# A change to a kernel

A Trainium2 kernel in raw Bass. Each change is traced through the code before it is run; then its result is given, and at the end why.

## The inputs

From the reference program:

~~~python
kernel_name = 'mk_gnn_preln_d2_gnn_r32_b4cbd6'
~~~

The reference program's inputs, by name, type and shape:

~~~text
x: float32 [50000, 256]
src: int32 [50000]
dst: int32 [50000]
edge_type_8: int32 [50000]
L0_gnn_weight: float32 [8, 256, 256]
L0_gnn_bias: float32 [256]
L1_gnn_W_self: float32 [256, 256]
L1_gnn_W_neigh: float32 [256, 256]
~~~

## The kernel

This version passes the check below. Parts that the changes do not touch are left out, as marked.

~~~python
import concourse.bass as bass
from concourse import mybir
from contextlib import ExitStack
F32 = mybir.dt.float32
F16 = mybir.dt.float16
I32 = mybir.dt.int32
ALU = mybir.AluOpType
ACT = mybir.ActivationFunctionType
P = 128
D = 256
KC = D // P
N = 50000
NE = 50000
R = 8
TOPK = 32
B = 4
BE = B * P
TILES = 392
NB = TILES // B
NBT = 106
SLOTS = NBT * B
COLS = 512
NPAD = TILES * P
SPARE = NPAD
ROWS = NPAD + BE
LOW = 2048
LOWBITS = 11
# ... lines 28 to 47 stand in the diff
        eng.wait_ge(sem, value)
class Steps:
    def __init__(self, sem, per):
        self.sem, self.per = sem, per
    def start(self, batch):
        self.base, self.k = batch * self.per, 0
    def mark(self, ins):
        ins.then_inc(self.sem, 1)
        self.k += 1
        assert self.k <= self.per
        return self.base + self.k
def graph_layers(nc, x, src, dst, etype, w_rel, bias, w_self, w_neigh, out):
    agg = nc.dram_tensor("agg", [ROWS, D], F32).ap()
    hs = nc.dram_tensor("hs", [NPAD, D], F32).ap()
    key0_rows = nc.dram_tensor("key0_rows", [SLOTS * P], F32).ap()
# ... lines 63 to 65 left out
    with ctx:
        def sb(name, shape, dt=F32):
            return ctx.enter_context(nc.sbuf_tensor(name, shape, dt))
        def sem(name):
            return ctx.enter_context(nc.semaphore(name))
        def pair(name):
            return [sem(f"{name}_even"), sem(f"{name}_odd")]
        bank = [ctx.enter_context(nc.psum_tensor(f"bank{i}", [P, 512], F32)) for i in range(8)]
        iota_i = sb("iota_i", [P, COLS], I32)
        iota_f = sb("iota_f", [P, COLS])
        iota_h = sb("iota_h", [P, COLS], F16)
        part_i = sb("part_i", [P, 1], I32)
        part_f = sb("part_f", [P, 1])
        spare_i = sb("spare_i", [P, B], I32)
        spare_f = sb("spare_f", [P, B])
        ident = sb("ident", [P, P])
# ... lines 82 to 90 stand in the diff
        raw = {n: sb(f"raw_{n}", [P, COLS // P, P], I32) for n in NAMES}
        rawf = {n: sb(f"rawf_{n}", [P, COLS // P, P]) for n in NAMES}
        tab = {n: sb(f"tab_{n}", [P, COLS]) for n in NAMES}
        lowrow = sb("lowrow", [P, COLS // P, P])
        src_i = sb("src_i", [P, COLS], I32)
# ... lines 96 to 105 stand in the diff
        pos = sb("pos", [P, COLS])
        tot = sb("tot", [P, R])
        cnt_i = sb("cnt_i", [P, R], I32)
        nbat = sb("nbat", [P, R])
        incl = sb("incl", [P, R])
        off = sb("off", [P, R])
        btype_f = sb("btype_f", [1, P])
        btype = sb("btype", [1, P], I32)
        key0 = sb("key0", [P, COLS])
# ... lines 115 to 124 stand in the diff
        h = two("h", [P, B, D])
        hT = two("hT", [P, KC, BE])
        msg = two("msg", [P, B * D])
        pick = [[sb(f"pick{p}{j}", [P, (j + 1) * P]) for j in range(B)] for p in range(2)]
        keyrow = two("keyrow", [P, BE])
        lowkey = two("lowkey", [P, BE])
        lowT = two("lowT", [P, BE], F16)
        gidx = two("gidx", [P, B], I32)
        sidx = two("sidx", [P, B], I32)
        keycol = two("keycol", [P, B])
        highcol = two("highcol", [P, B])
        seen = two("seen", [P, B])
        extra = two("extra", [P, B])
        stats = two("stats", [P, B, 6])
        mv = two("mv", [P, B, 2])
        std = two("std", [P, B])
        rstd = two("rstd", [P, B])
        shift = two("shift", [P, B])
        deg = two("deg", [P, B])
        agg_in = two("agg_in", [P, B, D])
        x2 = two("x2", [P, B, D])
# ... lines 146 to 151 stand in the diff
        consts = sem("consts")
        raw_in = sem("raw_in")
        weights_in = sem("weights_in")
        own = sem("own")
        dve_ready = sem("dve_ready")
# ... lines 157 to 169 stand in the diff
        stats0 = sem("stats0")
        var0 = sem("var0")
        std0 = sem("std0")
        recip0 = sem("recip0")
        rstd0 = sem("rstd0")
        col0 = sem("col0")
        h0 = sem("h0")
        pick0 = sem("pick0")
        hTmm0 = sem("hTmm0")
        hT0 = sem("hT0")
        msgmm0 = sem("msgmm0")
        msg0 = sem("msg0")
# ... lines 182 to 188 stand in the diff
        std_n = sem("std_n")
        recip_n = sem("recip_n")
        rstd_n = sem("rstd_n")
        h_n = sem("h_n")
        hTtr = sem("hTtr")
        hT_n = sem("hT_n")
        mm_n = sem("mm_n")
        neigh_n = sem("neigh_n")
        self_n = sem("self_n")
# ... lines 198 to 202 left out
        spare_set = sem("spare_set")
# ... lines 204 to 216 left out
        agg_halves = agg.rearrange("(s p r f) d -> s p r (f d)", s=2, p=P, f=2)
        passed = sem("passed")
        def wait_alone(eng, sem, value):
            eng.wait_ge(sem, value)
            eng.sem_inc(passed, 1)
        def edge0_over(eng):
            for q in range(2):
                eng.wait_ge(added0[q], 16 * B * (NBT // 2))
        def node_over(eng):
            for q in range(2):
                eng.wait_ge(y_stored[q], 16 * (NB // 2))
                eng.wait_ge(top_stored[q], 16 * (NB // 2))
        block = ctx.enter_context(nc.Block())
        @block.sync
        def _(sp):
            full = NE // P
            for name, a in zip(NAMES, (etype, src, dst)):
                sp.wait_ge(consts, 1)
                c3 = (COLS // P - 1) * P
                sp.dma_start(raw[name][:, 0:3, :],
                             a[0:c3 * P].rearrange("(c r p) -> r c p", r=P, p=P)).then_inc(raw_in, 16)
                sp.dma_start(raw[name][0:full - c3, 3, :],
# ... lines 239 to 255 stand in the diff
                sp.dma_start(v, tile[:, 0:whole, :]).then_inc(done, 16)
                sp.dma_start(dram[whole * P * P:tiles * P].rearrange("(r p) -> r p", p=P),
                             tile[0:tiles - whole * P, whole, :]).then_inc(done, 16)
            sp.wait_ge(rawf_done, 1)
            store_rows(key1_rows, rawf["dst"], TILES, key1_stored)
            store_rows(low1_rows, lowrow, TILES, key1_stored)
            sp.wait_ge(keyT_done, 1)
            store_rows(key0_rows, rawf["src"], SLOTS, key0_stored)
            sp.wait_ge(key0_stored, 32)
            def load_keys0(b, r, p):
# ... lines 266 to 272 stand in the diff
                last = isinstance(b, int) and b == NB - 1
                parts = (N - (NB - 1) * BE) // B if last else P
                rows = x[(NB - 1) * BE:N, :] if last else x[bass.ds(b * BE, BE), :]
                sp.dma_start(rows_in[p][0:parts, :, :].rearrange("p j d -> p (j d)"),
                             rows.rearrange("(p j) d -> p (j d)", j=B)).then_inc(loaded[p], 16)
                sp.dma_start(agg_in[p][:, :, :].rearrange("p j d -> p (j d)"),
                             agg[bass.ds(b * BE, BE), :].rearrange("(p j) d -> p (j d)", j=B)).then_inc(loaded[p], 16)
            def store_nodes(b, r, p):
                sp.wait_ge(y_n, b + 1)
                sp.dma_start(out[bass.ds(b * BE, BE), :].rearrange("(p j) d -> p (j d)", j=B),
                             msg[p][:, :]).then_inc(y_stored[p], 16)
# ... lines 284 to 290 stand in the diff
                wait_from(sp, pick1, b - 1, b, 2)
# ... lines 292 to 299 stand in the diff
        def _(pool):
            last = COLS // P - 1
# ... lines 302 to 308 stand in the diff
            nc.gpsimd.memset(upto[:, :], 1.0)
            nc.gpsimd.memset(eps[:, :], EPS)
# ... lines 311 to 317 stand in the diff
                                    base=-1, pattern=[[1, P]], channel_multiplier=-1)
            nc.gpsimd.affine_select(out=upto[:, BE - P:BE], in_=upto[:, BE - P:BE], compare_op=ALU.is_ge,
                                    fill=0.0, base=0, pattern=[[-1, P]], channel_multiplier=1)
            nc.gpsimd.iota(part_i[:, :], pattern=[[0, 1]], base=0, channel_multiplier=1)
            nc.gpsimd.iota(spare_i[:, :], pattern=[[P, B]], base=SPARE, channel_multiplier=1)
            nc.gpsimd.iota(iota_i[:, :], pattern=[[1, COLS]], base=0, channel_multiplier=0).then_inc(consts, 1)
            def gather0(b, r, p):
                wait_from(pool, h0, b - 1, b, 2)
                wait_alone(pool, staged0, b + 1)
                for j in range(B):
                    pool.indirect_dma_start(
                        out=rows_in[p][:, j, :], out_offset=None, in_=x[:, :],
                        in_offset=bass.IndirectOffsetOnAxis(ap=gidx[p][:, j:j + 1], axis=0),
                    ).then_inc(gathered0[p], 16)
            def add0(b, r, p):
                pool.wait_ge(msg0, b + 1)
                wait_from(pool, added0[1 - p], 16 * B * (r + p), b, 1)
                wait_alone(pool, sidx0, b + 1)
                for j in range(B):
                    pool.indirect_dma_start(
# ... lines 338 to 356 stand in the diff
                pool.wait_ge(self_n, b + 1)
                wait_from(pool, y_stored[p], 16 * r, b, 2)
# ... lines 359 to 367 stand in the diff
                for j in range(B):
                    pool.indirect_dma_start(
                        out=rows_in[p][:, j, :], out_offset=None, in_=hs[:, :],
                        in_offset=bass.IndirectOffsetOnAxis(ap=gidx[p][:, j:j + 1], axis=0),
                    ).then_inc(gathered1[p], 16)
            def add1(b, r, p):
                wait_from(pool, added1[1 - p], 16 * B * (r + p), b, 1)
                pool.wait_ge(msg1, b + 1)
                wait_alone(pool, sidx1, b + 1)
                for j in range(B):
                    pool.indirect_dma_start(
# ... lines 379 to 385 stand in the diff
            def link(ins):
                count[0] += 1
# ... lines 388 to 394 stand in the diff
            link(v.tensor_copy(spare_f[:, :], spare_i[:, :]))
            dve.wait_ge(raw_in, 16 * 9)
            for n in NAMES:
                link(v.tensor_copy(rawf[n][:, :, :], raw[n][:, :, :]))
            link(v.tensor_scalar(raw["type"][:, :, :], raw["dst"][:, :, :], P - 1, None, ALU.bitwise_and))
            link(v.tensor_copy(lowrow[:, :, :], raw["type"][:, :, :]))
            v.memset(key0[:, SLOTS:COLS], float(N)).then_inc(rawf_done, 1)
            for k, n in enumerate(NAMES):
                dve.wait_ge(pe_done, k + 1)
# ... lines 404 to 419 stand in the diff
                link(v.tensor_tensor_scan(scan[:, r, :], ones[:, 0:TILES], mask[:, :], 0.0, ALU.mult, ALU.add))
                link(v.tensor_copy(tot[:, r:r + 1], scan[:, r, TILES - 1:TILES]))
            v.memset(btype_f[:, :], 0.0).then_inc(dve_ready, 1)
            dve.wait_ge(pe_done, 4)
            before_me, total = bank[3][:, 0:R], bank[4][:, 0:R]
            link(v.tensor_scalar(cnt_i[:, :], total, float(BE - 1), None, ALU.add))
            link(v.tensor_scalar(cnt_i[:, :], cnt_i[:, :], 9, None, ALU.arith_shift_right))
            link(v.tensor_copy(nbat[:, :], cnt_i[:, :]))
            link(v.tensor_tensor_scan(incl[:, :], ones[:, 0:R], nbat[:, :], 0.0, ALU.mult, ALU.add))
            link(v.tensor_tensor(off[:, :], incl[:, :], nbat[:, :], ALU.subtract))
            link(v.scalar_tensor_tensor(off[:, :], off[:, :], float(BE), before_me, ALU.mult, ALU.add))
            for r in range(R):
                link(v.tensor_scalar(mask[:, :], tab["type"][:, 0:TILES], float(r), None, ALU.is_equal))
                link(v.scalar_tensor_tensor(tmp_f[:, 0:TILES], scan[:, r, :], off[:, r:r + 1], mask[:, :],
                                            ALU.add, ALU.mult))
# ... lines 435 to 460 stand in the diff
            link(v.tensor_scalar(dst_i[:, s], tmp_i[:, s], 31, None, ALU.bitwise_and))
            link(v.tensor_copy(tmp_f[:, s], dst_i[:, s]))
            v.memset(from0[:, SLOTS:COLS], 0)
            link(v.scalar_tensor_tensor(from0[:, s], tmp_f[:, s], float(LOW), m[1], ALU.mult, ALU.add))
            link(v.tensor_scalar(dst_i[:, s], tmp_i[:, s], 1023, 5, ALU.bitwise_and, ALU.arith_shift_right))
            link(v.tensor_copy(tmp_f[:, s], dst_i[:, s]))
            link(v.scalar_tensor_tensor(key0[:, s], tmp_f[:, s], float(LOW), m[0], ALU.mult, ALU.add))
            link(v.tensor_scalar(tmp_f[:, s], m[2], 0.5, float(N), ALU.is_lt, ALU.mult))
            link(v.tensor_tensor(key0[:, s], key0[:, s], tmp_f[:, s], ALU.add))
            t_ = slice(0, TILES)
            link(v.tensor_copy(tmp_i[:, t_], bank[3][:, t_]))
            link(v.tensor_scalar(dst_i[:, t_], tmp_i[:, t_], LOW - 1, None, ALU.bitwise_and))
            link(v.tensor_copy(deg_lo[:, :], dst_i[:, t_]))
            link(v.tensor_tensor(deg_hi[:, :], tmp_i[:, t_], deg_lo[:, :], ALU.subtract))
            v.tensor_copy(tmp_f[:, 0:1], key0[:, 0:1]).then_inc(dve_ready, 1)
            dve.wait_ge(pe_done, 5)
            v.tensor_copy(rawf["src"][:, :, :], bank[4][:, :].rearrange("p (c q) -> p c q", q=P)
                          ).then_inc(keyT_done, 1)
            def picks(p, done):
                for j in reversed(range(B)):
                    last = v.scalar_tensor_tensor(pick[p][j][:, :], keyrow[p][:, 0:(j + 1) * P],
                                                  keycol[p][:, j:j + 1], upto[:, (B - 1 - j) * P:BE],
                                                  ALU.is_equal, ALU.mult, accum_out=seen[p][:, j:j + 1])
                last.then_inc(done, 1)
            def targets(b, p, picked, extra_sem, done):
                dve.wait_ge(picked, b + 1)
                v.scalar_tensor_tensor(extra[p][:, :], seen[p][:, :], 1.5, spare_f[:, :], ALU.is_gt,
                                       ALU.mult).then_inc(extra_sem, 1)
                dve.wait_ge(extra_sem, b + 1)
                v.tensor_tensor(sidx[p][:, :], extra[p][:, :], keycol[p][:, :], ALU.max).then_inc(done, 1)
            def statistics(b, p, source, stats_sem, var_sem):
                for j in range(B):
                    last = v.bn_stats(stats[p][:, j, :], source[p][:, j, :])
                last.then_inc(stats_sem, 1)
                wait_alone(dve, stats_sem, b + 1)
                for j in range(B):
                    last = v.bn_aggr(mv[p][:, j, :], stats[p][:, j, :])
                last.then_inc(var_sem, 1)
            def scales(b, p, std_sem, recip_sem, done):
                dve.wait_ge(std_sem, b + 1)
                v.reciprocal(rstd[p][:, :], std[p][:, :]).then_inc(recip_sem, 1)
                dve.wait_ge(recip_sem, b + 1)
                v.scalar_tensor_tensor(shift[p][:, :], mv[p][:, :, 0], -1.0, rstd[p][:, :], ALU.mult,
                                       ALU.mult).then_inc(done, 1)
# ... lines 505 to 527 stand in the diff
                dve.wait_ge(x2_done, b + 1)
                statistics(b, p, x2, stats_n, var_n)
                scales(b, p, std_n, recip_n, rstd_n)
            def node_top(b, r, p):
                halves = [range(0, B // 2), range(B // 2, B)]
                ready = [None, None]
                steps.start(b)
# ... lines 535 to 541 stand in the diff
                            last = v.max(best[:, j, :], (work if k else neigh[p])[:, j, :])
                        ready[half] = steps.mark(last)
                    for half in range(2):
                        wait_alone(dve, topk_own, ready[half])
                        for j in halves[half]:
                            last = v.match_replace(work[:, j, :], best[:, j, :],
                                                   (work if k else neigh[p])[:, j, :], NEG)
                        ready[half] = steps.mark(last)
                wait_from(dve, top_stored[p], 16 * r, b, 2)
                for half in range(2):
                    dve.wait_ge(topk_own, ready[half])
                    for j in halves[half]:
# ... lines 554 to 560 stand in the diff
            degs = Steps(deg_own, 2)
            def edge1_front(b, r, p):
                wait_from(dve, sidx1, b - 1, b, 2)
                v.tensor_copy(highcol[p][:, :], node_high[:, bass.ds(b * B, B)])
                v.tensor_copy(keycol[p][:, :], tab["dst"][:, bass.ds(b * B, B)]).then_inc(col1, 1)
                dve.wait_ge(keys1_in[p], 32 * (r + 1))
                wait_from(dve, foldmm, 2 * b - 2, b, 2)
                v.tensor_scalar(lowT[p][:, :], lowkey[p][:, :], part_f[:, 0:1], None, ALU.is_equal)
                dve.wait_ge(col1, b + 1)
                picks(p, pick1)
            def edge1_back(b, r, p):
                dve.wait_ge(gathered1[p], 16 * B * (r + 1))
                v.tensor_copy(gidx[p][:, :], src_i[:, bass.ds(b * B + 2 * B, B)]).then_inc(staged1, 1)
                dve.wait_ge(degmm, b + 1)
                degs.start(b)
                for j in range(B):
                    last = v.scalar_tensor_tensor(junk[:, j, :], iota_f[:, 0:TILES], highcol[p][:, j:j + 1],
                                                  bank[j][:, 0:TILES], ALU.is_equal, ALU.mult,
                                                  accum_out=deg[p][:, j:j + 1])
                dve.wait_ge(deg_own, degs.mark(last))
                dve.wait_ge(deg_own, degs.mark(v.tensor_scalar_max(deg[p][:, :], deg[p][:, :], 1.0)))
                wait_from(dve, msg1, b - 1, b, 2)
# ... lines 583 to 589 stand in the diff
                act.wait_ge(var_sem, b + 1)
                nc.scalar.activation(std[p][:, :], mv[p][:, :, 1], ACT.Sqrt, bias=eps[:, 0:1]).then_inc(std_sem, 1)
                act.wait_ge(rstd_sem, b + 1)
                for j in range(B):
                    last = nc.scalar.activation(h[p][:, j, :], source[p][:, j, :], ACT.Relu,
                                                bias=shift[p][:, j:j + 1], scale=rstd[p][:, j:j + 1])
                last.then_inc(done, 1)
            def edge0_front(b, r, p):
                normalise(b, p, rows_in, var0, std0, rstd0, h0)
            def edge0_back(b, r, p):
                wait_from(act, added0[p], 16 * B * r, b, 2)
                for half in range(2):
# ... lines 602 to 608 stand in the diff
            def node_back(b, r, p):
                wait_from(act, top_n, b - 1, b, 2)
# ... lines 611 to 628 stand in the diff
                act.wait_ge(rdeg1, b + 1)
                for j in range(B):
                    if j % 2 == 0:
                        act.wait_ge(foldmm, 2 * b + j // 2 + 1)
                    last = nc.scalar.activation(msg[p][:, j * D:(j + 1) * D],
# ... lines 634 to 644 stand in the diff
                    last = nc.tensor.transpose(bank[k][:, c * P:(c + 1) * P], rawf[n][:, c, :], ident[:, :])
                last.then_inc(pe_done, 1)
# ... lines 647 to 666 stand in the diff
                pe.wait_ge(h0, b + 1)
                pe.wait_ge(pick0, b + 1)
                for c in range(KC):
                    for j in reversed(range(B)):
                        last = mm(bank[KC * p + c][:, 0:(j + 1) * P], h[p][:, j, c * P:(c + 1) * P],
                                  pick[p][j][:, :], start=(j == B - 1), stop=(j == 0))
                last.then_inc(hTmm0, 1)
            def edge0_product(b, r, p):
                rel = nc.tensor.value_load(btype[0:1, bass.ds(b, 1)], min_val=0, max_val=R - 1)
                pe.wait_ge(hT0, b + 1)
                for j in range(B):
                    for c in range(KC):
                        last = mm(bank[4 + 2 * p + j // 2][:, (j % 2) * D:(j % 2 + 1) * D],
                                  hT[p][:, c, j * P:(j + 1) * P],
                                  w0[:, bass.ds(rel, 1), c, :].rearrange("k r d -> k (r d)"),
# ... lines 682 to 688 stand in the diff
                for c in range(KC):
                    for j in range(B):
                        last = nc.tensor.transpose(bank[KC * p + c][:, j * P:(j + 1) * P],
                                                   h[p][:, j, c * P:(c + 1) * P], ident[:, :])
# ... lines 693 to 705 stand in the diff
                wait_from(pe, rdeg1, b, b, 1)
                for j in range(B):
                    mm(bank[j][:, 0:TILES], lowT[p][:, j * P:(j + 1) * P], deg_lo[:, :], start=True, stop=False)
                    last = mm(bank[j][:, 0:TILES], lowT[p][:, j * P:(j + 1) * P], deg_hi[:, :], start=False,
                              stop=True)
                last.then_inc(degmm, 1)
            def edge1_fold(b, r, p):
                pe.wait_ge(gathered1[p], 16 * B * (r + 1))
                wait_from(pe, msg1, b - 1, b, 2)
                for i in range(B):
                    for j in range(i, B):
                        last = mm(bank[4 + 2 * p + i // 2][:, (i % 2) * D:(i % 2 + 1) * D],
                                  pick[p][j][:, i * P:(i + 1) * P], rows_in[p][:, j, :],
# ... lines 719 to 725 stand in the diff
    import concourse.bacc as _bacc
    from concourse import mybir as _mybir
    from concourse.bass_utils import run_bass_kernel_spmd as _run
    nc = _bacc.Bacc("TRN2", target_bir_lowering=False, num_devices=1)
    arrays, args = {}, []
    for name in _INS:
        a = _np.ascontiguousarray(inputs[name])
        arrays[f"in_{name}"] = a
        args.append(nc.dram_tensor(f"in_{name}", a.shape, _mybir.dt.from_np(a.dtype), kind="ExternalInput").ap())
    args.append(nc.dram_tensor("out_rows", (ROWS, D), F32, kind="ExternalOutput").ap())
# ... lines 736 to 738 left out
~~~

## The check

Each version is built for the chip and then run in the instruction-level simulator with its race detector on. The run must end, and the outputs must be finite and agree with the reference within bounds. A version can fail by a data race, a semaphore race, a deadlock, NaN or inf, wrong values, a read of memory that it has not written, or a refusal by the build. The simulator fills memory that was never written with NaN and refuses most reads of bytes that still belong to an earlier tile.

## Change 1, to the kernel above

~~~diff
--- before.py
+++ after.py
@@ -28,20 +28,22 @@
 EPS = 1e-5
 NEG = -3.0e38
 assert TILES * P >= N and (NE + R * (BE - 1)) // BE <= NBT and NB % 2 == 0 and NBT % 2 == 0
-def pipeline(eng, nb, lag, head, tail):
-    first, last = 2 + lag, nb - 3 + lag % 2
-    def step(i, c):
-        for part, t in ((head, c), (tail, c - lag)):
+def pipeline(eng, nb, *parts):
+    deepest = max(lag for _, lag in parts)
+    first, last = 2 + deepest, nb - 3 + deepest % 2
+    def step(i, t):
+        for part, lag in parts:
+            b = t - lag
             if i is not None:
-                part(i * 2 + t, i + t // 2, t % 2)
-            elif 0 <= t < nb:
-                part(t, t // 2, t % 2)
+                part(i * 2 + b, i + b // 2, b % 2)
+            elif 0 <= b < nb:
+                part(b, b // 2, b % 2)
     for t in range(first):
         step(None, t)
     with eng.Fori(0, (last + 1 - first) // 2) as i:
         step(i, first)
         step(i, first + 1)
-    for t in range(last + 1, nb + lag):
+    for t in range(last + 1, nb + deepest):
         step(None, t)
 def wait_from(eng, sem, value, batch, first):
     if not isinstance(batch, int) or batch >= first:
@@ -82,9 +84,8 @@
         ones = sb("ones", [P, COLS])
         before = sb("before", [P, P])
         upto = sb("upto", [P, BE])
-        zeros = sb("zeros", [P, 4 * D])
         eps = sb("eps", [P, 1])
-        bias_sb = sb("bias_sb", [P, D])
+        bias2 = sb("bias2", [P, 2, D])
         w0 = sb("w0", [P, R, KC, D])
         w1 = sb("w1", [P, KC, 2 * D])
         NAMES = ("type", "src", "dst")
@@ -96,10 +97,10 @@
         dst_i = sb("dst_i", [P, COLS], I32)
         tmp_i = sb("tmp_i", [P, COLS], I32)
         tmp_f = sb("tmp_f", [P, COLS])
-        val = [sb(f"val{k}", [P, COLS]) for k in range(3)]
-        slot_tile = sb("slot_tile", [P, COLS])
-        slot_row = sb("slot_row", [P, COLS])
-        node_low = sb("node_low", [P, COLS])
+        SLOT_TILE, SLOT_ROW, LOW7, HIGH7, VALUES, FIELDS = 0, 1, 2, 3, 4, 7
+        fields = sb("fields", [P, COLS, FIELDS])
+        def field(k):
+            return fields[:, :, k]
         node_high = sb("node_high", [P, COLS])
         scan = sb("scan", [P, R, TILES])
         mask = sb("mask", [P, TILES])
@@ -115,10 +116,6 @@
         from0 = sb("from0", [P, COLS], I32)
         deg_lo = sb("deg_lo", [P, TILES], F16)
         deg_hi = sb("deg_hi", [P, TILES], F16)
-        one_tile = [sb(f"one_tile{p}", [P, SLOTS], F16) for p in range(2)]
-        one_row = [sb(f"one_row{p}", [P, 3, P], F16) for p in range(2)]
-        one_low = [sb(f"one_low{p}", [P, P], F16) for p in range(2)]
-        one_high = [sb(f"one_high{p}", [P, TILES], F16) for p in range(2)]
         def two(name, shape, dt=F32):
             return [sb(f"{name}{p}", shape, dt) for p in range(2)]
         rows_in = two("rows_in", [P, B, D])
@@ -146,6 +143,9 @@
         self_sb = two("self_sb", [P, B, D])
         neigh = two("neigh", [P, B, D])
         top = two("top", [P, B, D])
+        fields4 = two("fields4", [P, B, FIELDS])
+        one_tile, one_high, one_row, one_low = ([t[:, :, :].bitcast(F16) for t in pair_]
+                                                for pair_ in (x2, neigh, h, top))
         work = sb("work", [P, B, D])
         best = sb("best", [P, B, 8])
         junk = scan
@@ -157,13 +157,15 @@
         pe_done = sem("pe_done")
         rawf_done = sem("rawf_done")
         key1_stored = sem("key1_stored")
+        fields_done = sem("fields_done")
         hot = sem("hot")
         hot_used = sem("hot_used")
         keyT_done = sem("keyT_done")
         key0_stored = sem("key0_stored")
         btype_done = sem("btype_done")
         gathered0 = pair("gathered0")
-        agg_zeroed = sem("agg_zeroed")
+        bias_in = sem("bias_in")
+        agg_set = sem("agg_set")
         added0 = pair("added0")
         keys0_in = pair("keys0_in")
         staged0 = sem("staged0")
@@ -182,7 +184,7 @@
         extra0 = sem("extra0")
         sidx0 = sem("sidx0")
         loaded = pair("loaded")
-        pool_own = sem("pool_own")
+        relu_n = sem("relu_n")
         x2_done = sem("x2_done")
         stats_n = sem("stats_n")
         var_n = sem("var_n")
@@ -239,17 +241,19 @@
                              a[c3 * P:full * P].rearrange("(r p) -> r p", p=P)).then_inc(raw_in, 16)
                 sp.dma_start(raw[name][full - c3:full - c3 + 1, 3, 0:NE - full * P],
                              a[full * P:NE].rearrange("(r p) -> r p", r=1)).then_inc(raw_in, 16)
-            sp.wait_ge(consts, 2)
+            for k in range(2):
+                sp.dma_start(bias2[:, k, :], bias.unsqueeze(0).to_broadcast([P, D])).then_inc(bias_in, 16)
+            sp.wait_ge(bias_in, 32)
+            bias2_row = bias2[:, :, :].rearrange("p k d -> p (k d)")
             for s in range(2):
-                sp.dma_start(agg_halves[s].rearrange("p r f -> p r f"),
-                             zeros[:, 0:2 * D].unsqueeze(1).to_broadcast([P, ROWS // (4 * P), 2 * D])
-                             ).then_inc(agg_zeroed, 16)
-            sp.dma_start(out[SPARE:ROWS, :].rearrange("(p j) d -> p (j d)", j=B), zeros[:, :]).then_inc(spare_set, 16)
+                sp.dma_start(agg_halves[s], bias2_row.unsqueeze(1).to_broadcast([P, ROWS // (4 * P), 2 * D])
+                             ).then_inc(agg_set, 16)
+                sp.dma_start(out[SPARE + s * BE // 2:SPARE + (s + 1) * BE // 2, :].rearrange("(p k) d -> p (k d)", k=2),
+                             bias2_row).then_inc(spare_set, 16)
             for r in range(R):
                 sp.dma_start(w0[:, r, :, :], w_rel[r].rearrange("(c k) d -> k c d", c=KC)).then_inc(weights_in, 16)
             sp.dma_start(w1[:, :, 0:D], w_neigh.rearrange("(c k) d -> k c d", c=KC)).then_inc(weights_in, 16)
             sp.dma_start(w1[:, :, D:2 * D], w_self.rearrange("(c k) d -> k c d", c=KC)).then_inc(weights_in, 16)
-            sp.dma_start(bias_sb[:, :], bias.unsqueeze(0).to_broadcast([P, D])).then_inc(weights_in, 16)
             def store_rows(dram, tile, tiles, done):
                 whole = tiles // P
                 v = dram[0:whole * P * P].rearrange("(c r p) -> r c p", r=P, p=P)
@@ -266,7 +270,7 @@
                 wait_from(sp, pick0, b - 1, b, 2)
                 sp.dma_start(keyrow[p][:, :], key0_rows[bass.ds(b * BE, BE)].unsqueeze(0).to_broadcast([P, BE])
                              ).then_inc(keys0_in[p], 16)
-            pipeline(sp, NBT, 2, load_keys0, lambda b, r, p: None)
+            pipeline(sp, NBT, (load_keys0, 0))
             edge0_over(sp)
             def load_nodes(b, r, p):
                 wait_from(sp, x2_done, b - 1, b, 2)
@@ -284,7 +288,7 @@
                 sp.wait_ge(top_n, b + 1)
                 sp.dma_start(hs[bass.ds(b * BE, BE), :].rearrange("(p j) d -> p (j d)", j=B),
                              top[p][:, :, :].rearrange("p j d -> p (j d)")).then_inc(top_stored[p], 16)
-            pipeline(sp, NB, 2, load_nodes, store_nodes)
+            pipeline(sp, NB, (load_nodes, 0), (store_nodes, 3))
             node_over(sp)
             sp.wait_ge(key1_stored, 64)
             def load_keys1(b, r, p):
@@ -292,8 +296,8 @@
                 for tile, rows in ((keyrow, key1_rows), (lowkey, low1_rows)):
                     sp.dma_start(tile[p][:, :], rows[bass.ds(b * BE, BE)].unsqueeze(0).to_broadcast([P, BE])
                                  ).then_inc(keys1_in[p], 16)
-            pipeline(sp, NB, 2, load_keys1, lambda b, r, p: None)
-            sp.wait_ge(spare_set, 16)
+            pipeline(sp, NB, (load_keys1, 0))
+            sp.wait_ge(spare_set, 32)
             for q in range(2):
                 sp.wait_ge(added1[q], 16 * B * (NB // 2))
         @block.gpsimd
@@ -302,7 +306,6 @@
             nc.gpsimd.memset(raw["type"][:, last, :], R)
             nc.gpsimd.memset(raw["src"][:, last, :], 0)
             nc.gpsimd.memset(raw["dst"][:, last, :], N).then_inc(consts, 1)
-            nc.gpsimd.memset(zeros[:, :], 0.0).then_inc(consts, 1)
             nc.gpsimd.memset(ident[:, :], 0.0)
             nc.gpsimd.memset(ones[:, :], 1.0)
             nc.gpsimd.memset(before[:, :], 1.0)
@@ -311,7 +314,7 @@
             for q in range(2):
                 nc.gpsimd.memset(rows_in[q][:, :, :], 0.0)
             nc.gpsimd.memset(pos[:, :], 0.0).then_inc(consts, 1)
-            pool.wait_ge(consts, 3)
+            pool.wait_ge(consts, 2)
             nc.gpsimd.affine_select(out=ident[:, :], in_=ident[:, :], compare_op=ALU.not_equal, fill=1.0,
                                     base=0, pattern=[[-1, P]], channel_multiplier=1)
             nc.gpsimd.affine_select(out=before[:, :], in_=before[:, :], compare_op=ALU.is_ge, fill=0.0,
@@ -338,19 +341,13 @@
                         out=agg[:, :], out_offset=bass.IndirectOffsetOnAxis(ap=sidx[p][:, j:j + 1], axis=0),
                         in_=msg[p][:, j * D:(j + 1) * D], in_offset=None, compute_op=ALU.add,
                     ).then_inc(added0[p], 16)
-            pool.wait_ge(agg_zeroed, 32)
-            pipeline(pool, NBT, 2, gather0, add0)
+            pool.wait_ge(agg_set, 32)
+            pipeline(pool, NBT, (gather0, 0), (add0, 3))
             edge0_over(pool)
-            pool.wait_ge(weights_in, 16 * (R + 3))
-            own2 = Steps(pool_own, 2)
             def residual(b, r, p):
-                own2.start(b)
-                pool.wait_ge(loaded[p], 32 * (r + 1))
-                v = own2.mark(nc.gpsimd.tensor_tensor(agg_in[p][:, :, :], agg_in[p][:, :, :],
-                                                      bias_sb[:, :].unsqueeze(1).to_broadcast([P, B, D]), ALU.add))
-                wait_alone(pool, pool_own, v)
-                v = own2.mark(nc.gpsimd.tensor_scalar_max(agg_in[p][:, :, :], agg_in[p][:, :, :], 0.0))
-                pool.wait_ge(pool_own, v)
+                wait_alone(pool, loaded[p], 32 * (r + 1))
+                nc.gpsimd.tensor_scalar_max(agg_in[p][:, :, :], agg_in[p][:, :, :], 0.0).then_inc(relu_n, 1)
+                pool.wait_ge(relu_n, b + 1)
                 nc.gpsimd.tensor_tensor(x2[p][:, :, :], rows_in[p][:, :, :], agg_in[p][:, :, :],
                                         ALU.add).then_inc(x2_done, 1)
             def add_self(b, r, p):
@@ -359,9 +356,9 @@
                 pool.wait_ge(x2_done, b + 1)
                 nc.gpsimd.tensor_tensor(msg[p][:, :].rearrange("p (j d) -> p j d", j=B), x2[p][:, :, :],
                                         self_sb[p][:, :, :], ALU.add).then_inc(y_n, 1)
-            pipeline(pool, NB, 1, residual, add_self)
+            pipeline(pool, NB, (add_self, 2), (residual, 0))
             node_over(pool)
-            pool.wait_ge(spare_set, 16)
+            pool.wait_ge(spare_set, 32)
             def gather1(b, r, p):
                 wait_from(pool, foldmm, 2 * b - 2, b, 2)
                 wait_alone(pool, staged1, b + 1)
@@ -379,7 +376,7 @@
                         out=out[:, :], out_offset=bass.IndirectOffsetOnAxis(ap=sidx[p][:, j:j + 1], axis=0),
                         in_=msg[p][:, j * D:(j + 1) * D], in_offset=None, compute_op=ALU.add,
                     ).then_inc(added1[p], 16)
-            pipeline(pool, NB, 2, gather1, add1)
+            pipeline(pool, NB, (gather1, 0), (add1, 3))
         @block.vector
         def _(dve):
             count = [0]
@@ -388,7 +385,7 @@
                 ins.then_inc(own, 1)
                 dve.wait_ge(own, count[0])
             v = nc.vector
-            dve.wait_ge(consts, 4)
+            dve.wait_ge(consts, 3)
             v.tensor_copy(iota_f[:, :], iota_i[:, :])
             v.tensor_copy(iota_h[:, :], iota_i[:, :])
             v.tensor_copy(part_f[:, :], part_i[:, :])
@@ -404,16 +401,18 @@
                 link(v.tensor_copy(tab[n][:, :], bank[k][:, :]))
             v.tensor_copy(src_i[:, :], tab["src"][:, :])
             link(v.tensor_copy(dst_i[:, :], tab["dst"][:, :]))
-            for whole, table in ((src_i, val[0]), (dst_i, val[1])):
+            for whole, table in ((src_i, field(VALUES)), (dst_i, field(VALUES + 1))):
                 link(v.tensor_scalar(tmp_i[:, :], whole[:, :], LOW - 1, None, ALU.bitwise_and))
-                link(v.tensor_copy(table[:, :], tmp_i[:, :]))
+                link(v.tensor_copy(table, tmp_i[:, :]))
+            high_parts = field(VALUES + 2)
             link(v.tensor_scalar(tmp_i[:, :], src_i[:, :], LOWBITS, None, ALU.arith_shift_right))
-            link(v.tensor_scalar(val[2][:, :], tmp_i[:, :], 32.0, 1024.0, ALU.mult, ALU.add))
+            link(v.tensor_scalar(high_parts, tmp_i[:, :], 32.0, 1024.0, ALU.mult, ALU.add))
             link(v.tensor_scalar(tmp_i[:, :], dst_i[:, :], LOWBITS, None, ALU.arith_shift_right))
-            link(v.tensor_tensor(val[2][:, :], val[2][:, :], tmp_i[:, :], ALU.add))
+            link(v.tensor_tensor(high_parts, high_parts, tmp_i[:, :], ALU.add))
             link(v.tensor_scalar(tmp_i[:, :], dst_i[:, :], P - 1, None, ALU.bitwise_and))
-            link(v.tensor_copy(node_low[:, :], tmp_i[:, :]))
+            link(v.tensor_copy(field(LOW7), tmp_i[:, :]))
             link(v.tensor_scalar(tmp_i[:, :], dst_i[:, :], 7, None, ALU.arith_shift_right))
+            v.tensor_copy(field(HIGH7), tmp_i[:, :])
             link(v.tensor_copy(node_high[:, :], tmp_i[:, :]))
             for r in range(R):
                 link(v.tensor_scalar(mask[:, :], tab["type"][:, 0:TILES], float(r), None, ALU.is_equal))
@@ -435,26 +434,30 @@
                 link(v.tensor_tensor(pos[:, 0:TILES], pos[:, 0:TILES], tmp_f[:, 0:TILES], ALU.add))
             link(v.tensor_scalar(tmp_i[:, :], pos[:, :], -1.0, None, ALU.add))
             link(v.tensor_scalar(src_i[:, :], tmp_i[:, :], P - 1, None, ALU.bitwise_and))
-            link(v.tensor_copy(slot_row[:, :], src_i[:, :]))
+            link(v.tensor_copy(field(SLOT_ROW), src_i[:, :]))
             link(v.tensor_scalar(tmp_i[:, :], tmp_i[:, :], 7, None, ALU.arith_shift_right))
-            link(v.tensor_copy(slot_tile[:, :], tmp_i[:, :]))
+            link(v.tensor_copy(field(SLOT_TILE), tmp_i[:, :]))
             link(v.tensor_copy(src_i[:, :], tab["src"][:, :]))
             for r in range(R - 1):
                 link(v.scalar_tensor_tensor(btype_f[:, :], iota_f[0:1, 0:P], incl[0:1, r:r + 1], btype_f[:, :],
                                             ALU.is_ge, ALU.add))
             v.tensor_copy(btype[:, :], btype_f[:, :]).then_inc(btype_done, 1)
-            def one_hots(t, r, p):
-                wait_from(dve, hot_used, t - 1, t, 2)
-                col = bass.ds(t, 1)
-                v.tensor_scalar(one_tile[p][:, :], iota_h[:, 0:SLOTS], slot_tile[:, col], None, ALU.is_equal)
-                for k in range(3):
-                    v.tensor_scalar(one_row[p][:, k, :], iota_h[:, 0:P], slot_row[:, col], val[k][:, col],
-                                    ALU.is_equal, ALU.mult)
-                v.tensor_scalar(one_low[p][:, :], iota_h[:, 0:P], node_low[:, col], None, ALU.is_equal)
-                v.tensor_scalar(one_high[p][:, :], iota_h[:, 0:TILES], node_high[:, col], None,
-                                ALU.is_equal).then_inc(hot, 1)
-            pipeline(dve, TILES, 2, one_hots, lambda b, r, p: None)
-            dve.wait_ge(hot_used, TILES)
+            def one_hots(b, r, p):
+                wait_from(dve, hot_used, b - 1, b, 2)
+                v.tensor_copy(fields4[p][:, :, :], fields[:, bass.ds(b * B, B), :]).then_inc(fields_done, 1)
+                dve.wait_ge(fields_done, b + 1)
+                for j in range(B):
+                    f = [fields4[p][:, j, k:k + 1] for k in range(FIELDS)]
+                    v.tensor_scalar(one_tile[p][:, j, 0:SLOTS], iota_h[:, 0:SLOTS], f[SLOT_TILE], None, ALU.is_equal)
+                    for k in range(3):
+                        v.tensor_scalar(one_row[p][:, j, k * P:(k + 1) * P], iota_h[:, 0:P], f[SLOT_ROW],
+                                        f[VALUES + k], ALU.is_equal, ALU.mult)
+                    v.tensor_scalar(one_low[p][:, j, 0:P], iota_h[:, 0:P], f[LOW7], None, ALU.is_equal)
+                    last = v.tensor_scalar(one_high[p][:, j, 0:TILES], iota_h[:, 0:TILES], f[HIGH7], None,
+                                           ALU.is_equal)
+                last.then_inc(hot, 1)
+            pipeline(dve, NB, (one_hots, 0))
+            dve.wait_ge(hot_used, NB)
             m = [bank[k][:, 0:SLOTS] for k in range(3)]
             s = slice(0, SLOTS)
             link(v.tensor_copy(tmp_i[:, s], m[2]))
@@ -505,23 +508,24 @@
             for b in range(2):
                 v.tensor_copy(gidx[b][:, :], from0[:, b * B:(b + 1) * B]).then_inc(staged0, 1)
             def edge0_front(b, r, p):
-                dve.wait_ge(gathered0[p], 16 * B * (r + 1))
-                v.tensor_copy(gidx[p][:, :], from0[:, bass.ds(b * B + 2 * B, B)]).then_inc(staged0, 1)
                 wait_from(dve, sidx0, b - 1, b, 2)
                 v.tensor_copy(keycol[p][:, :], key0[:, bass.ds(b * B, B)]).then_inc(col0, 1)
-                statistics(b, p, rows_in, stats0, var0)
                 dve.wait_ge(keys0_in[p], 16 * (r + 1))
                 dve.wait_ge(col0, b + 1)
                 picks(p, pick0)
+                dve.wait_ge(gathered0[p], 16 * B * (r + 1))
+                v.tensor_copy(gidx[p][:, :], from0[:, bass.ds(b * B + 2 * B, B)]).then_inc(staged0, 1)
+                statistics(b, p, rows_in, stats0, var0)
                 scales(b, p, std0, recip0, rstd0)
             def edge0_back(b, r, p):
+                wait_from(dve, msgmm0, 2 * b - 2, b, 2)
                 dve.wait_ge(hTmm0, b + 1)
                 for c in range(KC):
                     last = v.tensor_copy(hT[p][:, c, :], bank[KC * p + c][:, :])
                 last.then_inc(hT0, 1)
                 wait_from(dve, added0[p], 16 * B * r, b, 2)
                 targets(b, p, pick0, extra0, sidx0)
-            pipeline(dve, NBT, 1, edge0_front, edge0_back)
+            pipeline(dve, NBT, (edge0_front, 0), (edge0_back, 1))
             edge0_over(dve)
             steps = Steps(topk_own, 2 * (TOPK // 8) * 2)
             def node_front(b, r, p):
@@ -535,7 +539,7 @@
                 for k in range(TOPK // 8):
                     for half in range(2):
                         if k == 0:
-                            wait_alone(dve, neigh_n, b * B + (half + 1) * (B // 2))
+                            wait_alone(dve, neigh_n, b + 1)
                         else:
                             wait_alone(dve, topk_own, ready[half])
                         for j in halves[half]:
@@ -554,7 +558,7 @@
                         last = v.scalar_tensor_tensor(top[p][:, j, :], work[:, j, :], NEG, neigh[p][:, j, :],
                                                       ALU.is_equal, ALU.mult)
                 last.then_inc(top_n, 1)
-            pipeline(dve, NB, 1, node_front, node_top)
+            pipeline(dve, NB, (node_front, 0), (node_top, 2))
             node_over(dve)
             for b in range(2):
                 v.tensor_copy(gidx[b][:, :], src_i[:, b * B:(b + 1) * B]).then_inc(staged1, 1)
@@ -583,7 +587,7 @@
                 v.reciprocal(rstd[p][:, :], deg[p][:, :]).then_inc(rdeg1, 1)
                 wait_from(dve, added1[p], 16 * B * r, b, 2)
                 targets(b, p, pick1, extra1, sidx1)
-            pipeline(dve, NB, 1, edge1_front, edge1_back)
+            pipeline(dve, NB, (edge1_front, 0), (edge1_back, 1))
         @block.scalar
         def _(act):
             def normalise(b, p, source, var_sem, std_sem, rstd_sem, done):
@@ -602,7 +606,7 @@
                     act.wait_ge(msgmm0, 2 * b + half + 1)
                     last = nc.scalar.copy(msg[p][:, half * 512:(half + 1) * 512], bank[4 + 2 * p + half][:, :])
                 last.then_inc(msg0, 1)
-            pipeline(act, NBT, 1, edge0_front, edge0_back)
+            pipeline(act, NBT, (edge0_front, 0), (edge0_back, 2))
             edge0_over(act)
             def node_front(b, r, p):
                 normalise(b, p, x2, var_n, std_n, rstd_n, h_n)
@@ -611,18 +615,17 @@
                 wait_from(act, y_n, b - 1, b, 2)
                 for j in range(B):
                     act.wait_ge(mm_n, b * B + j + 1)
-                    nc.scalar.copy(neigh[p][:, j, :], bank[4 + j][:, 0:D]).then_inc(neigh_n, 1)
                     last = nc.scalar.copy(self_sb[p][:, j, :], bank[4 + j][:, D:2 * D])
                 last.then_inc(self_n, 1)
+                for j in range(B):
+                    last = nc.scalar.copy(neigh[p][:, j, :], bank[4 + j][:, 0:D])
+                last.then_inc(neigh_n, 1)
             def node_turned(b, r, p):
                 act.wait_ge(hTtr, b + 1)
                 for c in range(KC):
                     last = nc.scalar.copy(hT[p][:, c, :], bank[KC * p + c][:, :])
                 last.then_inc(hT_n, 1)
-            def node_head(b, r, p):
-                node_front(b, r, p)
-                node_turned(b, r, p)
-            pipeline(act, NB, 1, node_head, node_back)
+            pipeline(act, NB, (node_front, 0), (node_back, 1), (node_turned, 0))
             node_over(act)
             def edge1_back(b, r, p):
                 wait_from(act, added1[p], 16 * B * r, b, 2)
@@ -634,11 +637,11 @@
                                                 bank[4 + 2 * p + j // 2][:, (j % 2) * D:(j % 2 + 1) * D],
                                                 ACT.Copy, scale=rstd[p][:, j:j + 1])
                 last.then_inc(msg1, 1)
-            pipeline(act, NB, 1, lambda b, r, p: None, edge1_back)
+            pipeline(act, NB, (edge1_back, 0))
         @block.tensor
         def _(pe):
             mm = nc.tensor.matmul
-            pe.wait_ge(consts, 4)
+            pe.wait_ge(consts, 3)
             pe.wait_ge(rawf_done, 1)
             for k, n in enumerate(NAMES):
                 for c in range(COLS // P):
@@ -647,20 +650,23 @@
             pe.wait_ge(dve_ready, 1)
             mm(bank[3][:, 0:R], before[:, :], tot[:, :], start=True, stop=True)
             mm(bank[4][:, 0:R], ones[:, 0:P], tot[:, :], start=True, stop=True).then_inc(pe_done, 1)
-            def collect(t, r, p):
-                first = isinstance(t, int) and t == 0
-                final = isinstance(t, int) and t == TILES - 1
-                pe.wait_ge(hot, t + 1)
-                for k in range(3):
-                    mm(bank[k][:, 0:SLOTS], one_row[p][:, k, :], one_tile[p][:, :], start=first, stop=final)
-                mm(bank[3][:, 0:TILES], one_low[p][:, :], one_high[p][:, :], start=first,
-                   stop=final).then_inc(hot_used, 1)
-            pipeline(pe, TILES, 2, collect, lambda b, r, p: None)
+            def collect(b, r, p):
+                pe.wait_ge(hot, b + 1)
+                for j in range(B):
+                    first = isinstance(b, int) and b == 0 and j == 0
+                    final = isinstance(b, int) and b == NB - 1 and j == B - 1
+                    for k in range(3):
+                        mm(bank[k][:, 0:SLOTS], one_row[p][:, j, k * P:(k + 1) * P], one_tile[p][:, j, 0:SLOTS],
+                           start=first, stop=final)
+                    last = mm(bank[3][:, 0:TILES], one_low[p][:, j, 0:P], one_high[p][:, j, 0:TILES],
+                              start=first, stop=final)
+                last.then_inc(hot_used, 1)
+            pipeline(pe, NB, (collect, 0))
             pe.wait_ge(dve_ready, 2)
             for c in range(COLS // P):
                 last = nc.tensor.transpose(bank[4][:, c * P:(c + 1) * P], key0[:, c * P:(c + 1) * P], ident[:, :])
             last.then_inc(pe_done, 1)
-            pe.wait_ge(weights_in, 16 * (R + 3))
+            pe.wait_ge(weights_in, 16 * (R + 2))
             pe.wait_ge(btype_done, 1)
             pe.wait_ge(keyT_done, 1)
             def edge0_fold(b, r, p):
@@ -682,7 +688,7 @@
                                   start=(c == 0), stop=(c == KC - 1))
                     if j % 2:
                         last.then_inc(msgmm0, 1)
-            pipeline(pe, NBT, 1, edge0_fold, edge0_product)
+            pipeline(pe, NBT, (edge0_fold, 0), (edge0_product, 1))
             edge0_over(pe)
             def node_turn(b, r, p):
                 pe.wait_ge(h_n, b + 1)
@@ -693,13 +699,13 @@
                 last.then_inc(hTtr, 1)
             def node_product(b, r, p):
                 pe.wait_ge(hT_n, b + 1)
-                wait_from(pe, self_n, b, b, 1)
+                wait_from(pe, neigh_n, b, b, 1)
                 for j in range(B):
                     for c in range(KC):
                         last = mm(bank[4 + j][:, :], hT[p][:, c, j * P:(j + 1) * P], w1[:, c, :],
                                   start=(c == 0), stop=(c == KC - 1))
                     last.then_inc(mm_n, 1)
-            pipeline(pe, NB, 1, node_turn, node_product)
+            pipeline(pe, NB, (node_turn, 0), (node_product, 0))
             node_over(pe)
             def edge1_degree(b, r, p):
                 pe.wait_ge(pick1, b + 1)
@@ -719,7 +725,7 @@
                                   start=(j == i), stop=(j == B - 1))
                     if i % 2:
                         last.then_inc(foldmm, 1)
-            pipeline(pe, NB, 1, edge1_degree, edge1_fold)
+            pipeline(pe, NB, (edge1_fold, 1), (edge1_degree, 0))
 _INS = ["x", "src", "dst", "edge_type_8", "L0_gnn_weight", "L0_gnn_bias", "L1_gnn_W_self", "L1_gnn_W_neigh"]
 def kernel(**inputs):
     import numpy as _np
~~~

### Trace

1. Hunks in order.
   - `pipeline` takes any number of (part, lag) pairs.
   - `zeros` and `bias_sb` go, `bias2` [P,2,256] comes. `val`, `slot_tile`, `slot_row`, `node_low` become `fields` [P,512,7].
   - The `one_*` tiles become fp16 views of `x2`, `neigh`, `h`, `top`; `fields4` is new.
   - Semaphores `fields_done`, `bias_in`, `agg_set`, `relu_n` are added or renamed. `consts`, `weights_in`, `spare_set` counts change.
   - SP seeds `agg` and the spare rows of `out` with the bias. The residual loses its bias add.
   - One-hots and `collect` work per batch of four tiles (banks 0 to 3).
   - Edge0: DVE front reordered, back gains `msgmm0`; Pool adds lag 3, ACT back lag 2.
   - Node: Pool, DVE, ACT, PE lags move; `neigh_n` counts batches. Edge1: PE order swapped, Pool adds lag 3.

2. `pipeline` bounds. Lag 0, nb=98: first 2, last 95, 47 trips cover 2..95, then 96, 97. Lag 3, nb=106: first 5, last 104, 50 trips, then t=105..108. A part with lag 3 has b=2,3 in trip 0, so p=0,1 and r=i+1; a part with lag 0 has b=5, r=i+2, p=1. Lags 1 and 2 give 47 trips (3..96) and 46 trips (4..95) for nb=98. Batches 0 and nb-1 are always Python ints, so `start`, `stop` and the partial last load remain correct.

3. Counts. `consts` now gets three increments: the raw memsets, `pos`, the last iota. Pool waits 2; DVE and PE wait 3. `weights_in` gets R+2 DMAs. `agg_set`, `spare_set` and `bias_in` get two each and are awaited at 32, the full total. These agree.

4. Bias seeding. ROWS=50688 and ROWS/512=99, so each half is 128×99×512 elements. Spare rows: 256 per `s`, two per partition, ending at ROWS. `bias2` is written by two DMAs and awaited before its reads. Relu of (bias + sum) in the residual equals the old arithmetic up to rounding.

5. `fields`. Are all seven columns written before `fields4` copies them? SLOT_TILE, SLOT_ROW, LOW7, HIGH7 and VALUES..VALUES+2 are written over all 512 columns. The unlinked HIGH7 copy is followed by a linked copy, and the Trainium skill's ScalarE/VectorE queues are strict FIFO. The copy to `fields4` is itself waited on through `fields_done`. Views are 512 fp16 wide against uses of 424, 392, 384 and 128. Space shrinks: 12288+5120+5312 bytes out, 14336+2048+224 in.

6. One-hot reuse. `one_hots(b)` waits `hot_used` ≥ b-1, so `collect(b-2)` is done. DVE ends with `hot_used` ≥ 98 before anything later rewrites `h`, since ACT's first `h` needs `rstd0`. Closed.

7. Edge0 deadlock? At step t Pool does gather(t), add(t-3). DVE back(b) awaits add(b-2), issued at Pool step b+1 after gather(b+1). That gather needs h0(b-1) and gidx from front(b-1), both earlier than DVE back(b). add(b-2) needs msg0(b-2), from ACT step b, which needs product(b-2) at PE step b-1. No cycle.

8. Edge0 buffers. `hT[p]` is now guarded by `wait_from(dve, msgmm0, 2 * b - 2, b, 2)`, i.e. product(b-2). `pick[p]` and `h[p]` follow `hTmm0` of b-2, awaited in DVE back(b-2) at step b-1. `mv`, `shift` and `rstd` of b-2 are free since gathered0(b) implies h0(b-2).

9. PSUM banks 4+2p and 5+2p. `edge0_product` waits only on `hT0` ≥ b+1 before writing them. ACT back(b-2) reads them with `nc.scalar.copy(msg[p]..., bank[4 + 2 * p + half])`. What orders that read before product(b)? With ACT lag 1, back(b-2) ran at step b-1, before front(b), so h0(b) carried it. With lag 2 step b is front(b), then back(b-2), so h0(b) no longer does.

10. Middle trip, b=50: hT0(50) comes from DVE back(50) at step 51, after front(51). front(51)'s `scales` awaits std0(51), issued by ACT at step 51 after back(48) at step 50. ACT is FIFO, so the read is complete. Closed for every batch with a front(b+1).

11. Last batch, b=105 (p=1, banks 6, 7). There is no front(106).
   - DVE step 106 is back(105) alone: it waits `msgmm0` ≥ 208 (product(103)) and `hTmm0` ≥ 106, copies, raises `hT0` to 106.
   - `hTmm0` comes from fold(105), needing h0(105) and pick0(105). ACT's h0(105) precedes back(103) at step 105.
   - DVE back(104) before it waits added0[0] ≥ 16·4·52, adds through batch 102. That gives msg0(102), not msg0(103). add0(102)'s own waits are `msg0` ≥ 103, `sidx0` and added0[1] through 101.
   - The `added0[1]` ≥ 16·4·52 wait in back(105) comes after `hT0` is raised, so it does not help.
   - product(104) before it, at PE step 105, waits hT0(104), implying std0(105), hence only ACT back(102).
   So nothing orders ACT back(103), reading banks 6 and 7, before product(105) writes them. By the Trainium skill's PSUM page, a TensorE write and a ScalarE read on one bank and quadrant are not arbitrated.

12. Is it only theoretical? After front(105) ACT can start back(103) at once if add0(101) is done. The fold, DVE copy and add0(102) wait usually take longer, so timing favours the read. The order is still missing.

13. Node. Product(b) waits `neigh_n` ≥ b: ACT back(b-1) ran its last copy, so banks 4..7 are free. ACT back(b-1) runs before turned(b), product(b) after; no cycle. `x2[p]` is rewritten in residual(b) after add_self(b-2), which awaited `self_n`, covering ACT's normalise(b-2). `neigh`, `self_sb`, `top`, `msg` keep their waits `top_n`, `y_n`, `top_stored`, `y_stored`.

14. Edge1. Fold(b) waits `msg1` ≥ b-1, protecting banks 4+2p explicitly. Degree(b) waits rdeg1(b-1), from DVE step b after front(b), whose `foldmm` ≥ 2b-2 is met by fold(b-2) at PE step b-1. add1(b-3) at Pool step b needs only earlier work. No cycle.

15. Weighing: seeding, counts, aliasing and the other phases close. The single opening is at the drain of edge0, where ACT's greater lag removes the order between back(103) and product(105) on banks 6 and 7. A detector that goes by ordering reports a data race there; one that goes by overlap in time may see none. The forecast is a data race.

Verdict before the run: it fails with a data race (chance of passing: 30 in 100).

### Result

The version failed with a data race.

~~~text
PsumBankConflict: PSUM bank conflict (core 0): PE WRITE(bank6) and the earlier Activation READ(bank6) both use PSUM bank 6, partitions 0-31, and nothing orders them: the earlier instruction is Activation instruction #737 and engine PE is only synchronized with Activation instructions through #736.
Prior Instruction I-2765 : ACT TensorCopy wait:S[msgmm0]>=207 out=[dt.float32@msg1_set:[[1024, 128], [1, 512]]] in=[dt.float32@bank6_set:[[512, 128], [1, 512]]] 
Current Instruction I-3433 :  PE Matmult out=[dt.float32@bank6_set:[[512, 128], [1, 256]]] in=[dt.float32@w0_set:R[PE_tmp_3431][[4096, 128], [1, 256]], dt.float32@hT1_set:[[1024, 128], [1, 128]]] start_tensor_calc=True stop_tensor_calc=False tile_size=(128, 128) tile_position=(0, 0) 
~~~

## Trying a fix

Step 11 found it. `msgmm0`>=207 is 2·103+0+1, so the Activation read #737 of `bank6_set` is half 0 of ACT's `edge0_back(103)`; the PE write with `hT1_set` is `edge0_product(105)`, j=0. PE knows ACT only through #736. PE needs its own wait on `msg0` for batch b-2.

~~~diff
--- before.py
+++ after.py
@@ -681,4 +681,5 @@
                 rel = nc.tensor.value_load(btype[0:1, bass.ds(b, 1)], min_val=0, max_val=R - 1)
                 pe.wait_ge(hT0, b + 1)
+                wait_from(pe, msg0, b - 1, b, 2)
                 for j in range(B):
                     for c in range(KC):
~~~

`msg0` ≥ b-1 means that both bank copies of batch b-2 have finished, so every product, the one of batch 105 included, follows the read of its banks. `msg0` rises only on ACT, in order. No cycle arises: ACT's back(b-2) needs product(b-2) and add0(b-4), both earlier than product(b). Batches 0 and 1 follow no edge0 reader. No memory is added. The remaining risk is a second fault in the later phases, which this one hid. Chance of passing: 86 in 100.

The patched version passed the check.

The run confirms that the `msg0` wait supplies the missing order under this check; the patched version was not run on a chip. The patch cures the fault. For batches followed by a front(b+1) it restates an order already held. It keeps ACT's lag of 2 and gives up only the chance for product(105) to start before back(103) has read its banks. `edge1_fold` already has the like wait on `msg1`.

## Why change 1 failed

The rule that decides the case comes from the message and the Trainium skill's PSUM page: a TensorE write and a ScalarE read on one bank and quadrant are not arbitrated and must be guarded by a semaphore. Before the change ACT's lag of 1 put back(103) ahead of front(105), so h0(105) carried the read to PE. A chip that overlaps the two could get `PSUM_COLLISION` and wrong reads; an early matmul could also overwrite the product. How often they would overlap is not run.

The trace in hindsight. The forecast was right, and step 11 decided it. Recounted, its `msg0` through batch 102, `msgmm0` ≥ 208 and `hTmm0` ≥ 106 all hold. Step 1 is wrong in one detail: in the node phase ACT's lags stay 0 and 1, and only the order of its parts changes. Step 12 leaves out that back(103) also waits for `msgmm0`. Neither bears on the forecast. Step 12's "timing favours the read" is a guess about durations that no run shows. The result settles step 15's doubt about the detector: it goes by ordering, since the message says "nothing orders them". It also agrees with step 10: the reported write is in the last batch. The pass of the patched version bears out that the other phases close under this check.

To carry over. When a stage of a software pipeline gets a greater lag, recheck each PSUM bank and buffer it uses against the next conflicting access on another engine, and trace the last batches separately, where a later batch may no longer supply an indirect order.
